# A change to a kernel

A Trainium2 kernel in Tile for eight cores. Each change is traced through the code before it is run; then its result is given, and at the end why.

## The inputs

From the reference program:

~~~python
kernel_name = 'mk_prb_d1_jaxref_r4_b32457'
~~~

The reference program's inputs, by name, type and shape, before any split over the cores:

~~~text
L0_attn_x: bfloat16 [4, 1024, 256]
L0_attn_Wq: bfloat16 [256, 256]
L0_attn_Wk: bfloat16 [256, 64]
L0_attn_Wv: bfloat16 [256, 64]
L0_attn_Wo: bfloat16 [256, 256]
L0_ffn_router_weight: bfloat16 [16, 256]
L0_ffn_router_bias: bfloat16 [16]
L0_ffn_w_gate: bfloat16 [16, 128, 256]
L0_ffn_w_up: bfloat16 [16, 128, 256]
L0_ffn_w_down: bfloat16 [16, 256, 128]
~~~

## The kernel

This version passes the check below.

~~~python
import concourse.bass as bass
import concourse.tile as tile
from concourse import mybir
from concourse.libnrt import (
    PhysicalAddress,
    get_dma_mask_from_physical,
    logical_to_physical_core_id,
)
BF = mybir.dt.bfloat16
F32 = mybir.dt.float32
ACTF = mybir.ActivationFunctionType
ALU = mybir.AluOpType
ENG = mybir.EngineType
AX = mybir.AxisListType
N_RANKS = 8
NJ = 4
NG = 4
NE = 16
def input_shard_spec():
    return {"L0_attn_x": (("core_a", "core_b"), "hbm", None)}
def _phys(arm, rank):
    first = arm.logical - arm.logical % N_RANKS
    return logical_to_physical_core_id(first + rank, arm.node_id_4 & 1, trn_type="TRN2")
def _send(tcc, arm, to_rank, sem, pairs):
    me, to = arm.pa.phys, _phys(arm, to_rank)
    mask = get_dma_mask_from_physical(me, to)
    pa = PhysicalAddress.from_phys(to)
    engines = [e for e in range(16) if mask >> e & 1]
    per = len(engines) // len(pairs)
    transfers = []
    for k, (src, dst) in enumerate(pairs):
        m = sum(1 << e for e in engines[k * per:(k + 1) * per])
        transfers.append(
            bass.RemoteDMATransfer(
                dma_engine_mask=m,
                srcs=[src],
                dsts=[bass.Dst(dst, rid=pa.rid, pnc=pa.pnc, write_sem=sem.sem)],
                alu_op=bass.HOSTGEN_ALU_COPY,
            )
        )
    tcc.remote_dma_fused(transfers)
def _n_engines(arm, frm, to):
    return bin(get_dma_mask_from_physical(_phys(arm, frm), _phys(arm, to))).count("1")
def kernel(tc, ins, outs):
    nc = tc.nc
    v, act, pe, pool, sp = nc.vector, nc.scalar, nc.tensor, nc.gpsimd, nc.sync
    out = outs[0]
    x_in = ins["L0_attn_x"]
    with (
        tc.sbuf_pool(name="const", bufs=1) as cp,
        tc.sbuf_pool(name="work", bufs=2) as wp,
        tc.sbuf_pool(name="prob", bufs=4) as prp,
        tc.psum_pool(name="ps_s", bufs=2) as ps_s,
        tc.psum_pool(name="ps_o", bufs=2) as ps_o,
        tc.psum_pool(name="ps_m", bufs=2) as ps_m,
        tc.tile_pool(name="dram", bufs=1, space=bass.MemoryType.DRAM) as dp,
    ):
        x_sb = cp.tile([128, NJ, 256], BF, name="x_sb")
        kvx = cp.tile([128, 2560], BF, name="kvx")
        kvo = cp.tile([128, 2560], BF, name="kvo")
        gath = cp.tile([128, NJ, N_RANKS, 256], BF, name="gath")
        for h in range(2):
            sp.dma_start(
                out=x_sb[64 * h:64 * h + 64],
                in_=x_in[0].rearrange("(p j) h -> p j h", j=NJ)[64 * h:64 * h + 64],
            )
        wk_sb = cp.tile([128, 2, 64], BF, name="wk_sb")
        wv_sb = cp.tile([128, 2, 64], BF, name="wv_sb")
        wq_sb = cp.tile([128, 2, 256], BF, name="wq_sb")
        act.dma_start(out=wk_sb[:], in_=ins["L0_attn_Wk"].rearrange("(c p) n -> p c n", p=128))
        act.dma_start(out=wq_sb[:], in_=ins["L0_attn_Wq"].rearrange("(c p) n -> p c n", p=128))
        act.dma_start(out=wv_sb[:], in_=ins["L0_attn_Wv"].rearrange("(c p) n -> p c n", p=128))
        rw_sb = cp.tile([NE, 256], BF, name="rw_sb")
        sp.dma_start(out=rw_sb[:], in_=ins["L0_ffn_router_weight"][:, :])
        bias_b = cp.tile([128, NE], BF, name="bias_b")
        sp.dma_start(out=bias_b[:], in_=ins["L0_ffn_router_bias"][:].partition_broadcast(128))
        wo_p = cp.tile([128, NG, 256], BF, name="wo_p")
        pool.memset(wo_p[:], 0.0)
        wg_n = cp.tile([128, NE, 256], BF, name="wg_n")
        wu_n = cp.tile([128, NE, 256], BF, name="wu_n")
        wd_n = cp.tile([128, NE, 2, 128], BF, name="wd_n")
        for q in range(4):
            es = slice(4 * q, 4 * q + 4)
            sp.dma_start(out=wg_n[:, es, :], in_=ins["L0_ffn_w_gate"][es].rearrange("e i h -> i e h"))
            sp.dma_start(out=wu_n[:, es, :], in_=ins["L0_ffn_w_up"][es].rearrange("e i h -> i e h"))
        for q in range(4):
            es = slice(4 * q, 4 * q + 4)
            for c in range(2):
                sp.dma_start(out=wd_n[:, es, c, :],
                             in_=ins["L0_ffn_w_down"][es, 128 * c:128 * c + 128, :].rearrange("e p i -> p e i"))
        wo_v = ins["L0_attn_Wo"].rearrange("(g h d) n -> h d g n", g=NG, h=4)
        for h in range(4):
            sp.dma_start(out=wo_p[32 * h:32 * h + 16, :, :], in_=wo_v[h])
        ident = cp.tile([128, 128], BF, name="ident")
        pool.memset(ident[:], 0.0)
        pool.affine_select(out=ident[:], in_=ident[:], compare_op=ALU.not_equal, fill=1.0,
                           base=0, pattern=[[-1, 128]], channel_multiplier=1)
        ones = cp.tile([128, 128], BF, name="ones")
        pool.memset(ones[:], 1.0)
        sel = cp.tile([128, 4], BF, name="sel")
        pool.memset(sel[:], 0.0)
        pool.affine_select(out=sel[:], in_=sel[:], compare_op=ALU.not_equal, fill=1.0,
                           base=-16, pattern=[[-32, 4]], channel_multiplier=1)
        wk_p = cp.tile([128, 2, NG, 4, 32], BF, name="wk_p")
        wq_p = cp.tile([128, 2, NG, 4, 32], BF, name="wq_p")
        pool.memset(wk_p[:], 0.0)
        pool.memset(wq_p[:], 0.0)
        v_own = kvo[:, 2048:].rearrange("p (j g d) -> p j g d", j=4, g=NG)
        pool.memset(kvo[:, 2048:], 1.0)
        for c in range(2):
            pool.tensor_copy(
                wk_p[:, c, :, :, 0:16],
                wk_sb[:, c, :].rearrange("p (g d) -> p g d", g=NG).unsqueeze(2).to_broadcast([128, NG, 4, 16]))
        for c in range(2):
            pool.tensor_copy(
                wq_p[:, c, :, :, 0:16].rearrange("p g h d -> p (g h) d"),
                wq_sb[:, c, :].rearrange("p (a d) -> p a d", d=16))
        st = cp.tile([128, NJ, 6], F32, name="st")
        mv = cp.tile([128, NJ, 2], F32, name="mv")
        for j in range(NJ):
            v.bn_stats(st[:, j, :], x_sb[:, j, :])
            v.bn_aggr(mv[:, j, :], st[:, j, :])
        std = cp.tile([128, NJ], F32, name="std")
        eps = cp.tile([128, 1], F32, name="eps")
        v.memset(eps[:], 1e-5)
        act.activation(std[:], mv[:, :, 1], ACTF.Sqrt, bias=eps[:, 0:1])
        rstd = cp.tile([128, NJ], F32, name="rstd")
        v.reciprocal(rstd[:], std[:])
        xn = cp.tile([128, NJ, 256], BF, name="xn")
        for j in range(NJ):
            v.tensor_scalar(xn[:, j, :], x_sb[:, j, :], mv[:, j, 0:1], rstd[:, j:j + 1],
                            op0=ALU.subtract, op1=ALU.mult)
        xnT = cp.tile([128, 2, 512], BF, name="xnT")
        pt = ps_m.tile([128, 2, 512], BF, name="pt", tag="m")
        for j in range(NJ):
            for c in range(2):
                pe.transpose(pt[:, c, 128 * j:128 * j + 128], xn[:, j, 128 * c:128 * c + 128], ident[:])
        v.tensor_copy(xnT[:, 0], pt[:, 0])
        act.copy(xnT[:, 1], pt[:, 1])
        qT = cp.tile([128, NG, 512], BF, name="qT")
        for g in range(NG):
            kp = ps_o.tile([128, 512], F32, name="kp", tag="o")
            for c in range(2):
                pe.matmul(kp[:], lhsT=wk_p[:, c, g].rearrange("p h d -> p (h d)"), rhs=xnT[:, c, :],
                          start=c == 0, stop=c == 1)
            act.copy(kvo[:, 512 * g:512 * g + 512], kp[:])
            qp = ps_m.tile([128, 512], F32, name="qp", tag="m")
            for c in range(2):
                pe.matmul(qp[:], lhsT=wq_p[:, c, g].rearrange("p h d -> p (h d)"), rhs=xnT[:, c, :],
                          start=c == 0, stop=c == 1)
            v.tensor_copy(qT[:, g, :], qp[:])
        vp = ps_o.tile([128, 4, 64], F32, name="vp", tag="o")
        for j in range(NJ):
            for c in range(2):
                pe.matmul(vp[:, j, :], lhsT=xnT[:, c, 128 * j:128 * j + 128], rhs=wv_sb[:, c, :],
                          start=c == 0, stop=c == 1)
        v.tensor_copy(v_own[:, :, :, 0:16], vp[:].rearrange("p j (g d) -> p j g d", g=NG))
        with tc.collective(replica_groups=[list(range(N_RANKS))], shared_outs=[kvx[:], gath[:]], sems=1 + NJ) as tcc:
            for arm in tc.SwitchCoreId([ENG.Pool], n=256):
                me = arm.logical % N_RANKS
                _send(tcc, arm, me ^ 1, tcc.sems[0],
                      [(kvo[:], kvx[:])])
            tcc.wait_inc(tcc.sems[0], 16, acquire=[kvx[:]])
            xT = cp.tile([128, 2, 512], BF, name="xT")
            rwT = cp.tile([128, 2, NE], BF, name="rwT")
            comb = cp.tile([128, NJ, NE], BF, name="comb")
            combT = cp.tile([NE, 512], BF, name="combT")
            cb = cp.tile([128, NE, 512], BF, name="cb")
            scr = dp.tile([NE, 512], BF, name="scr")
            def router_a():
                p1 = ps_m.tile([128, 2, 512], BF, name="p1", tag="m")
                for j in range(NJ):
                    for c in range(2):
                        pe.transpose(p1[:, c, 128 * j:128 * j + 128], x_sb[:, j, 128 * c:128 * c + 128], ident[:])
                v.tensor_copy(xT[:], p1[:])
                p2 = ps_m.tile([128, 2, NE], BF, name="p2", tag="m")
                for c in range(2):
                    pe.transpose(p2[:, c, :], rw_sb[:, 128 * c:128 * c + 128], ident[0:NE, 0:NE])
                v.tensor_copy(rwT[:], p2[:])
            def router_b():
                lp = ps_m.tile([128, NJ + 1, NE], F32, name="lp", tag="m")
                for j in range(NJ):
                    for c in range(2):
                        pe.matmul(lp[:, j, :], lhsT=xT[:, c, 128 * j:128 * j + 128], rhs=rwT[:, c, :],
                                  start=c == 0, stop=c == 1)
                for c in range(2):
                    pe.matmul(lp[:, NJ, :], lhsT=ones[:], rhs=rwT[:, c, :], start=c == 0, stop=c == 1)
                sh = [128, NJ, NE]
                cs = cp.tile([128, NE], F32, name="cs")
                v.tensor_copy(cs[:], lp[:, NJ, :])
                t1 = cp.tile(sh, F32, name="t1")
                v.tensor_tensor(t1[:], cs[:].unsqueeze(1).to_broadcast(sh), mv[:, :, 0:1].to_broadcast(sh), op=ALU.mult)
                t2 = cp.tile(sh, F32, name="t2")
                v.tensor_tensor(t2[:], lp[:, 0:NJ, :], t1[:], op=ALU.subtract)
                t3 = cp.tile(sh, F32, name="t3")
                v.tensor_tensor(t3[:], t2[:], rstd[:].unsqueeze(2).to_broadcast(sh), op=ALU.mult)
                th = cp.tile(sh, F32, name="th")
                act.activation(th[:], t3[:], ACTF.Tanh, scale=0.5)
                sc = cp.tile(sh, F32, name="sc")
                v.tensor_scalar(sc[:], th[:], 0.5, 0.5, op0=ALU.mult, op1=ALU.add)
                s = cp.tile(sh, F32, name="s")
                v.tensor_tensor(s[:], sc[:], bias_b[:].unsqueeze(1).to_broadcast(sh), op=ALU.add)
                s4 = s[:].rearrange("p j (g k) -> p (j g) k", k=4)
                pr = cp.tile([128, 16, 6], F32, name="pr")
                v.tensor_tensor(pr[:, :, 0:2], s4[:, :, 0:2], s4[:, :, 2:4], op=ALU.add)
                v.tensor_tensor(pr[:, :, 2:4], s4[:, :, 0:4:2], s4[:, :, 1:4:2], op=ALU.add)
                v.tensor_tensor(pr[:, :, 4:5], s4[:, :, 0:1], s4[:, :, 3:4], op=ALU.add)
                v.tensor_tensor(pr[:, :, 5:6], s4[:, :, 1:2], s4[:, :, 2:3], op=ALU.add)
                gs = cp.tile([128, NJ, 4], F32, name="gs")
                v.tensor_reduce(gs[:].rearrange("p j g -> p (j g)"), pr[:], axis=AX.X, op=ALU.max)
                sh4 = [128, NJ, 4, 4]
                other = gs[:].unsqueeze(2).to_broadcast(sh4)
                this = gs[:].unsqueeze(3).to_broadcast(sh4)
                c1 = cp.tile(sh4, F32, name="c1")
                v.tensor_tensor(c1[:], other, this, op=ALU.is_gt)
                c2 = cp.tile(sh4, F32, name="c2")
                v.tensor_tensor(c2[:], other, this, op=ALU.is_equal)
                v.tensor_tensor(c2[:], c2[:], tri[:].unsqueeze(1).to_broadcast(sh4), op=ALU.mult)
                v.tensor_tensor(c1[:], c1[:], c2[:], op=ALU.add)
                bt = cp.tile([128, NJ * 4], F32, name="bt")
                v.tensor_reduce(bt[:], c1[:].rearrange("p j g k -> p (j g) k"), axis=AX.X, op=ALU.add)
                gm = cp.tile([128, NJ * 4], F32, name="gm")
                v.tensor_scalar(gm[:], bt[:], 1.5, None, op0=ALU.is_lt)
                pen = cp.tile([128, NJ * 4], F32, name="pen")
                v.tensor_scalar(pen[:], gm[:], 1.0, 1e9, op0=ALU.subtract, op1=ALU.mult)
                mk = cp.tile([128, 16, 4], F32, name="mk")
                v.tensor_tensor(mk[:], s4, gm[:].unsqueeze(2).to_broadcast([128, 16, 4]), op=ALU.mult)
                v.tensor_tensor(mk[:], mk[:], pen[:].unsqueeze(2).to_broadcast([128, 16, 4]), op=ALU.add)
                mkj = mk[:].rearrange("p (j g) k -> p j (g k)", j=NJ)
                m8 = cp.tile([128, NJ, 8], F32, name="m8")
                rp = cp.tile([128, NJ, NE], F32, name="rp")
                for j in range(NJ):
                    v.max(m8[:, j, :], mkj[:, j, :])
                v.tensor_copy(m8[:, :, 4:8], m8[:, :, 0:1].to_broadcast([128, NJ, 4]))
                for j in range(NJ):
                    v.match_replace(rp[:, j, :], m8[:, j, :], mkj[:, j, :], -3e38)
                pk = cp.tile([128, NJ, NE], F32, name="pk")
                v.tensor_scalar(pk[:], rp[:], -1e38, None, op0=ALU.is_lt)
                ws = cp.tile([128, NJ, NE], F32, name="ws")
                v.tensor_tensor(ws[:], sc[:], pk[:], op=ALU.mult)
                wsum = cp.tile([128, NJ], F32, name="wsum")
                v.tensor_reduce(wsum[:], ws[:], axis=AX.X, op=ALU.add)
                v.tensor_scalar(wsum[:], wsum[:], 1e-20, 0.8, op0=ALU.add, op1=ALU.mult)
                wr = cp.tile([128, NJ], F32, name="wr")
                v.reciprocal(wr[:], wsum[:])
                v.tensor_tensor(comb[:], ws[:], wr[:].unsqueeze(2).to_broadcast(sh), op=ALU.mult)
            def router_c():
                p3 = ps_m.tile([NE, 512], BF, name="p3", tag="m")
                for j in range(NJ):
                    pe.transpose(p3[:, 128 * j:128 * j + 128], comb[:, j, :], ident[:])
                v.tensor_copy(combT[:], p3[:])
                sp.dma_start(out=scr[:], in_=combT[:])
                for q in range(4):
                    sp.dma_start(out=cb[:, 4 * q:4 * q + 4, :],
                                 in_=scr[4 * q:4 * q + 4, :].partition_broadcast(128))
            tri = cp.tile([128, 4, 4], F32, name="tri")
            pool.memset(tri[:], 1.0)
            pool.affine_select(out=tri[:], in_=tri[:], compare_op=ALU.is_gt, fill=0.0,
                               base=0, pattern=[[1, 4], [-1, 4]], channel_multiplier=0)
            wguT = cp.tile([128, NE, 4, 128], BF, name="wguT")
            wdT = cp.tile([128, NE, 2, 128], BF, name="wdT")
            def tr_gu(q):
                p = ps_m.tile([128, 2, 4, 128], BF, name="ptg", tag="m")
                for e2 in range(2):
                    e = 2 * q + e2
                    for c in range(2):
                        pe.transpose(p[:, e2, c, :], wg_n[:, e, 128 * c:128 * c + 128], ident[:])
                    for c in range(2):
                        pe.transpose(p[:, e2, 2 + c, :], wu_n[:, e, 128 * c:128 * c + 128], ident[:])
                v.tensor_copy(wguT[:, 2 * q:2 * q + 2], p[:])
            def tr_d(q):
                p = ps_m.tile([128, 4, 2, 128], BF, name="ptd", tag="m")
                for e4 in range(4):
                    for c in range(2):
                        pe.transpose(p[:, e4, c, :], wd_n[:, 4 * q + e4, c, :], ident[:])
                v.tensor_copy(wdT[:, 4 * q:4 * q + 4], p[:])
            hT = cp.tile([128, NE, 512], BF, name="hT")
            def expert(e):
                gp = ps_m.tile([128, 512], F32, name="gp", tag="m")
                for c in range(2):
                    pe.matmul(gp[:], lhsT=wguT[:, e, c, :], rhs=xnT[:, c, :], start=c == 0, stop=c == 1)
                th = wp.tile([128, 512], F32, name="thx")
                act.activation(th[:], gp[:], ACTF.Tanh, scale=0.5)
                up = ps_m.tile([128, 512], F32, name="up", tag="m")
                for c in range(2):
                    pe.matmul(up[:], lhsT=wguT[:, e, 2 + c, :], rhs=xnT[:, c, :], start=c == 0, stop=c == 1)
                a1 = wp.tile([128, 512], BF, name="a1")
                v.scalar_tensor_tensor(a1[:], th[:], 1.0, gp[:], op0=ALU.add, op1=ALU.mult)
                a2 = wp.tile([128, 512], BF, name="a2")
                v.tensor_tensor(a2[:], a1[:], up[:], op=ALU.mult)
                pool.tensor_tensor(hT[:, e, :], a2[:], cb[:, e, :], op=ALU.mult)
            on = cp.tile([128, NJ, NG, 128], BF, name="on")
            def post(j, ot):
                osb = wp.tile([128, NG, 128], BF, name="osb")
                v.tensor_copy(osb[:], ot[:])
                sm = ps_m.tile([128, 16], F32, name="sm", tag="m")
                for g in range(NG):
                    pe.matmul(sm[:, 4 * g:4 * g + 4], lhsT=osb[:, g, :], rhs=sel[:], start=True, stop=True)
                r = wp.tile([128, 16, 32], BF, name="r")
                rr = wp.tile([128, 16], F32, name="rr")
                v.reciprocal(rr[:], sm[:])
                v.tensor_copy(r[:], rr[:].unsqueeze(2).to_broadcast([128, 16, 32]))
                rb = ps_m.tile([128, NG, 128], F32, name="rb", tag="m")
                for g in range(NG):
                    pe.matmul(rb[:, g, :], lhsT=r[:, 4 * g:4 * g + 4, :].rearrange("p a b -> p (a b)"), rhs=ident[:],
                              start=True, stop=True)
                v.tensor_tensor(on[:, j], osb[:], rb[:], op=ALU.mult)
            def finish(j):
                y = ps_m.tile([128, 256], F32, name="y", tag="m")
                for e in range(NE):
                    pe.matmul(y[:], lhsT=hT[:, e, 128 * j:128 * j + 128], rhs=wdT[:, e].rearrange("p c i -> p (c i)"),
                              start=e == 0, stop=False)
                for g in range(NG):
                    pe.matmul(y[:], lhsT=on[:, j, g, :], rhs=wo_p[:, g, :], start=False, stop=g == NG - 1)
                ob = wp.tile([128, 256], BF, name="ob")
                v.tensor_tensor(ob[:], y[:], x_sb[:, j, :], op=ALU.add)
                for arm in tc.SwitchCoreId([ENG.Pool, ENG.SP], n=256):
                    me = arm.logical % N_RANKS
                    if me:
                        _send(tcc, arm, 0, tcc.sems[1 + j], [(ob[:], gath[:, j, me, :])])
                    else:
                        total = sum(_n_engines(arm, r, 0) for r in range(1, N_RANKS))
                        tcc.wait_inc(tcc.sems[1 + j], total, acquire=[gath[:, j]])
                        o_v = out.rearrange("b (s p j) h -> p (b s) j h", s=2, j=NJ)
                        sp.dma_start(out=o_v[:, 0, j, :], in_=ob[:])
                        sp.dma_start(out=o_v[:, 1:N_RANKS, j, :], in_=gath[:, j, 1:N_RANKS, :])
            tasks = {}
            def at(i, f, *a):
                tasks.setdefault(i, []).append((f, a))
            at(0, router_a)
            at(1, router_b)
            at(3, router_c)
            for q in range(8):
                at(4 + q, tr_gu, q)
            for q in range(4):
                at(12 + q, tr_d, q)
            for e in range(NE):
                at(14 + (e * 5) // 2, expert, e)
            for j in range(3):
                at(54 + 3 * j, finish, j)
            it = 0
            pend = None
            def av(pr_t, ot, j, s, g, hp):
                kv = kvo if s == 0 else kvx
                vv = kv[:, 2048:].rearrange("p (j g d) -> p j g d", j=4, g=NG)
                for c in range(4):
                    for h2 in range(2):
                        h = 2 * hp + h2
                        pe.matmul(ot[32 * h:32 * h + 32, g, :], lhsT=vv[:, c, g, :], rhs=pr_t[:, h2, c, :],
                                  start=(s == 0 and g == 0 and c == 0), stop=(s == 1 and g == NG - 1 and c == 3),
                                  skip_group_check=True)
            for j in range(NJ):
                ot = ps_o.tile([128, NG, 128], F32, name="ot", tag="o")
                for s in range(2):
                    for g in range(NG):
                        for hp in range(2):
                            kv = kvo if s == 0 else kvx
                            sc_t = ps_s.tile([128, 2, 4, 128], F32, name="sc_t", tag="s")
                            for c in range(4):
                                for h2 in range(2):
                                    h = 2 * hp + h2
                                    pe.matmul(sc_t[:, h2, c, :],
                                              lhsT=kv[32 * h:32 * h + 32, 512 * g + 128 * c:512 * g + 128 * c + 128],
                                              rhs=qT[32 * h:32 * h + 32, g, 128 * j:128 * j + 128],
                                              start=True, stop=True)
                            if pend is not None:
                                av(*pend)
                            pr_t = prp.tile([128, 2, 4, 128], BF, name="pr_t")
                            act.activation(pr_t[:].rearrange("p a b c -> p (a b c)"),
                                           sc_t[:].rearrange("p a b c -> p (a b c)"), ACTF.Exp, scale=0.25)
                            pend = (pr_t, ot, j, s, g, hp)
                            for f, a in tasks.get(it, []):
                                f(*a)
                            it += 1
                av(*pend)
                pend = None
                post(j, ot)
            finish(3)
~~~

## The check

Each version is built for the chip and then run in the instruction-level simulator with its race detector on. The run must end, and the outputs must be finite and agree with the reference within bounds. A version can fail by a data race, a semaphore race, a deadlock, NaN or inf, wrong values, a read of memory that it has not written, or a refusal by the build. The simulator fills memory that was never written with NaN and refuses most reads of bytes that still belong to an earlier tile. Tile gives a tile its slot at its first write; tiles of one tag take their slots in the order in which the code first writes them, while other ready work may be reordered; a deadlock over slots is found when the kernel is built.

## Change 1, to the kernel above

~~~diff
--- before.py
+++ after.py
@@ -47,35 +47,32 @@
     out = outs[0]
     x_in = ins["L0_attn_x"]
     with (
+        tc.manual_schedule(),
         tc.sbuf_pool(name="const", bufs=1) as cp,
         tc.sbuf_pool(name="work", bufs=2) as wp,
-        tc.sbuf_pool(name="prob", bufs=4) as prp,
-        tc.psum_pool(name="ps_s", bufs=2) as ps_s,
-        tc.psum_pool(name="ps_o", bufs=2) as ps_o,
-        tc.psum_pool(name="ps_m", bufs=2) as ps_m,
+        tc.sbuf_pool(name="prob", bufs=26) as prp,
+        tc.psum_pool(name="ps_s", bufs=3) as ps_s,
+        tc.psum_pool(name="ps_a", bufs=1) as ps_a,
+        tc.psum_pool(name="ps_b", bufs=1) as ps_b,
         tc.tile_pool(name="dram", bufs=1, space=bass.MemoryType.DRAM) as dp,
     ):
         x_sb = cp.tile([128, NJ, 256], BF, name="x_sb")
         kvx = cp.tile([128, 2560], BF, name="kvx")
         kvo = cp.tile([128, 2560], BF, name="kvo")
         gath = cp.tile([128, NJ, N_RANKS, 256], BF, name="gath")
-        for h in range(2):
-            sp.dma_start(
-                out=x_sb[64 * h:64 * h + 64],
-                in_=x_in[0].rearrange("(p j) h -> p j h", j=NJ)[64 * h:64 * h + 64],
-            )
+        x_v = x_in[0].rearrange("(p j) h -> p j h", j=NJ)
+        sp.dma_start(out=x_sb[:, 0:2], in_=x_v[:, 0:2])
+        act.dma_start(out=x_sb[:, 2:4], in_=x_v[:, 2:4])
         wk_sb = cp.tile([128, 2, 64], BF, name="wk_sb")
         wv_sb = cp.tile([128, 2, 64], BF, name="wv_sb")
         wq_sb = cp.tile([128, 2, 256], BF, name="wq_sb")
-        act.dma_start(out=wk_sb[:], in_=ins["L0_attn_Wk"].rearrange("(c p) n -> p c n", p=128))
+        sp.dma_start(out=wk_sb[:], in_=ins["L0_attn_Wk"].rearrange("(c p) n -> p c n", p=128))
         act.dma_start(out=wq_sb[:], in_=ins["L0_attn_Wq"].rearrange("(c p) n -> p c n", p=128))
-        act.dma_start(out=wv_sb[:], in_=ins["L0_attn_Wv"].rearrange("(c p) n -> p c n", p=128))
+        sp.dma_start(out=wv_sb[:], in_=ins["L0_attn_Wv"].rearrange("(c p) n -> p c n", p=128))
         rw_sb = cp.tile([NE, 256], BF, name="rw_sb")
         sp.dma_start(out=rw_sb[:], in_=ins["L0_ffn_router_weight"][:, :])
         bias_b = cp.tile([128, NE], BF, name="bias_b")
         sp.dma_start(out=bias_b[:], in_=ins["L0_ffn_router_bias"][:].partition_broadcast(128))
-        wo_p = cp.tile([128, NG, 256], BF, name="wo_p")
-        pool.memset(wo_p[:], 0.0)
         wg_n = cp.tile([128, NE, 256], BF, name="wg_n")
         wu_n = cp.tile([128, NE, 256], BF, name="wu_n")
         wd_n = cp.tile([128, NE, 2, 128], BF, name="wd_n")
@@ -88,79 +85,103 @@
             for c in range(2):
                 sp.dma_start(out=wd_n[:, es, c, :],
                              in_=ins["L0_ffn_w_down"][es, 128 * c:128 * c + 128, :].rearrange("e p i -> p e i"))
-        wo_v = ins["L0_attn_Wo"].rearrange("(g h d) n -> h d g n", g=NG, h=4)
-        for h in range(4):
-            sp.dma_start(out=wo_p[32 * h:32 * h + 16, :, :], in_=wo_v[h])
+        warm = cp.tile([128, 512], BF, name="warm")
+        v.memset(warm[:], 0.0)
+        tick = cp.tile([128, 1], F32, name="tick")
+        eps = cp.tile([128, 1], F32, name="eps")
+        v.memset(eps[:], 1e-5)
+        act.activation(tick[:], eps[:], ACTF.Sqrt)
+        wmp = ps_s.tile([128, 2, 512], F32, name="wmp", tag="s")
+        for i in range(12):
+            pe.matmul(wmp[:, i % 2, :], lhsT=warm[:, 0:128], rhs=warm[:], start=True, stop=True)
         ident = cp.tile([128, 128], BF, name="ident")
         pool.memset(ident[:], 0.0)
         pool.affine_select(out=ident[:], in_=ident[:], compare_op=ALU.not_equal, fill=1.0,
                            base=0, pattern=[[-1, 128]], channel_multiplier=1)
+        wk_p = cp.tile([128, 2, NG, 4, 32], BF, name="wk_p")
+        wq_p = cp.tile([128, 2, NG, 4, 32], BF, name="wq_p")
+        pool.memset(wk_p[:], 0.0)
+        pool.memset(wq_p[:], 0.0)
+        for g in range(NG):
+            pool.tensor_copy(
+                wk_p[:, :, g, :, 0:16],
+                wk_sb[:, :, 16 * g:16 * g + 16].unsqueeze(2).to_broadcast([128, 2, 4, 16]))
+            pool.tensor_copy(
+                wq_p[:, :, g, :, 0:16], wq_sb[:, :, 64 * g:64 * g + 64].rearrange("p c (h d) -> p c h d", d=16))
+            if g == 0:
+                st = cp.tile([128, NJ, 6], F32, name="st")
+                mv = cp.tile([128, NJ, 2], F32, name="mv")
+                std = cp.tile([128, NJ], F32, name="std")
+                rstd = cp.tile([128, NJ], F32, name="rstd")
+                xn = cp.tile([128, NJ, 256], BF, name="xn")
+                for jj in (0, 2):
+                    for j in (jj, jj + 1):
+                        v.bn_stats(st[:, j, :], x_sb[:, j, :])
+                    for j in (jj, jj + 1):
+                        v.bn_aggr(mv[:, j, :], st[:, j, :])
+                act.activation(std[:], mv[:, :, 1], ACTF.Sqrt, bias=eps[:, 0:1])
+                v.reciprocal(rstd[:], std[:])
+                act.activation(tick[:], eps[:], ACTF.Exp)
+                for j in range(NJ):
+                    (pool if j == 3 else v).tensor_scalar(
+                        xn[:, j, :], x_sb[:, j, :], mv[:, j, 0:1], rstd[:, j:j + 1],
+                        op0=ALU.subtract, op1=ALU.mult)
+        v_own = kvo[:, 2048:].rearrange("p (j g d) -> p j g d", j=4, g=NG)
+        pool.memset(kvo[:, 2048:], 1.0)
         ones = cp.tile([128, 128], BF, name="ones")
         pool.memset(ones[:], 1.0)
         sel = cp.tile([128, 4], BF, name="sel")
         pool.memset(sel[:], 0.0)
         pool.affine_select(out=sel[:], in_=sel[:], compare_op=ALU.not_equal, fill=1.0,
                            base=-16, pattern=[[-32, 4]], channel_multiplier=1)
-        wk_p = cp.tile([128, 2, NG, 4, 32], BF, name="wk_p")
-        wq_p = cp.tile([128, 2, NG, 4, 32], BF, name="wq_p")
-        pool.memset(wk_p[:], 0.0)
-        pool.memset(wq_p[:], 0.0)
-        v_own = kvo[:, 2048:].rearrange("p (j g d) -> p j g d", j=4, g=NG)
-        pool.memset(kvo[:, 2048:], 1.0)
-        for c in range(2):
-            pool.tensor_copy(
-                wk_p[:, c, :, :, 0:16],
-                wk_sb[:, c, :].rearrange("p (g d) -> p g d", g=NG).unsqueeze(2).to_broadcast([128, NG, 4, 16]))
-        for c in range(2):
-            pool.tensor_copy(
-                wq_p[:, c, :, :, 0:16].rearrange("p g h d -> p (g h) d"),
-                wq_sb[:, c, :].rearrange("p (a d) -> p a d", d=16))
-        st = cp.tile([128, NJ, 6], F32, name="st")
-        mv = cp.tile([128, NJ, 2], F32, name="mv")
-        for j in range(NJ):
-            v.bn_stats(st[:, j, :], x_sb[:, j, :])
-            v.bn_aggr(mv[:, j, :], st[:, j, :])
-        std = cp.tile([128, NJ], F32, name="std")
-        eps = cp.tile([128, 1], F32, name="eps")
-        v.memset(eps[:], 1e-5)
-        act.activation(std[:], mv[:, :, 1], ACTF.Sqrt, bias=eps[:, 0:1])
-        rstd = cp.tile([128, NJ], F32, name="rstd")
-        v.reciprocal(rstd[:], std[:])
-        xn = cp.tile([128, NJ, 256], BF, name="xn")
-        for j in range(NJ):
-            v.tensor_scalar(xn[:, j, :], x_sb[:, j, :], mv[:, j, 0:1], rstd[:, j:j + 1],
-                            op0=ALU.subtract, op1=ALU.mult)
+        tri = cp.tile([128, 4, 4], F32, name="tri")
+        pool.memset(tri[:], 1.0)
+        pool.affine_select(out=tri[:], in_=tri[:], compare_op=ALU.is_gt, fill=0.0,
+                           base=0, pattern=[[1, 4], [-1, 4]], channel_multiplier=0)
+        wo_p = cp.tile([128, NG, 256], BF, name="wo_p")
+        pool.memset(wo_p[:], 0.0)
+        wo_v = ins["L0_attn_Wo"].rearrange("(g h d) n -> h d g n", g=NG, h=4)
+        for h in range(4):
+            sp.dma_start(out=wo_p[32 * h:32 * h + 16, :, :], in_=wo_v[h])
         xnT = cp.tile([128, 2, 512], BF, name="xnT")
-        pt = ps_m.tile([128, 2, 512], BF, name="pt", tag="m")
+        pts = [ps.tile([128, 512], BF, name="pt", tag="m") for ps in (ps_a, ps_b)]
         for j in range(NJ):
             for c in range(2):
-                pe.transpose(pt[:, c, 128 * j:128 * j + 128], xn[:, j, 128 * c:128 * c + 128], ident[:])
-        v.tensor_copy(xnT[:, 0], pt[:, 0])
-        act.copy(xnT[:, 1], pt[:, 1])
+                pe.transpose(pts[c][:, 128 * j:128 * j + 128], xn[:, j, 128 * c:128 * c + 128], ident[:])
+        v.tensor_copy(xnT[:, 0], pts[0][:])
+        act.copy(xnT[:, 1], pts[1][:])
         qT = cp.tile([128, NG, 512], BF, name="qT")
-        for g in range(NG):
-            kp = ps_o.tile([128, 512], F32, name="kp", tag="o")
-            for c in range(2):
-                pe.matmul(kp[:], lhsT=wk_p[:, c, g].rearrange("p h d -> p (h d)"), rhs=xnT[:, c, :],
-                          start=c == 0, stop=c == 1)
-            act.copy(kvo[:, 512 * g:512 * g + 512], kp[:])
-            qp = ps_m.tile([128, 512], F32, name="qp", tag="m")
-            for c in range(2):
-                pe.matmul(qp[:], lhsT=wq_p[:, c, g].rearrange("p h d -> p (h d)"), rhs=xnT[:, c, :],
-                          start=c == 0, stop=c == 1)
-            v.tensor_copy(qT[:, g, :], qp[:])
-        vp = ps_o.tile([128, 4, 64], F32, name="vp", tag="o")
-        for j in range(NJ):
-            for c in range(2):
-                pe.matmul(vp[:, j, :], lhsT=xnT[:, c, 128 * j:128 * j + 128], rhs=wv_sb[:, c, :],
-                          start=c == 0, stop=c == 1)
-        v.tensor_copy(v_own[:, :, :, 0:16], vp[:].rearrange("p j (g d) -> p j g d", g=NG))
+        def project(g, kp, qp, eng_k):
+            for w_p, o in ((wk_p, kp), (wq_p, qp)):
+                for c in range(2):
+                    pe.matmul(o, lhsT=w_p[:, c, g].rearrange("p h d -> p (h d)"), rhs=xnT[:, c, :],
+                              start=c == 0, stop=c == 1)
+            if eng_k is act:
+                act.copy(kvo[:, 512 * g:512 * g + 512], kp)
+            else:
+                v.tensor_copy(kvo[:, 512 * g:512 * g + 512], kp)
+            v.tensor_copy(qT[:, g, :], qp)
+        def project_m(g, eng_k=None):
+            kp = ps_a.tile([128, 512], F32, name="kp", tag="m")
+            qp = ps_b.tile([128, 512], F32, name="qp", tag="m")
+            project(g, kp[:], qp[:], eng_k)
+        kq = ps_s.tile([128, 2, 512], F32, name="kq", tag="s")
+        project(0, kq[:, 0], kq[:, 1], act)
+        def project_v():
+            vp = ps_a.tile([128, 4, 64], F32, name="vp", tag="m")
+            for j in range(NJ):
+                for c in range(2):
+                    pe.matmul(vp[:, j, :], lhsT=xnT[:, c, 128 * j:128 * j + 128], rhs=wv_sb[:, c, :],
+                              start=c == 0, stop=c == 1)
+            v.tensor_copy(v_own[:, :, :, 0:16], vp[:].rearrange("p j (g d) -> p j g d", g=NG))
         with tc.collective(replica_groups=[list(range(N_RANKS))], shared_outs=[kvx[:], gath[:]], sems=1 + NJ) as tcc:
-            for arm in tc.SwitchCoreId([ENG.Pool], n=256):
-                me = arm.logical % N_RANKS
-                _send(tcc, arm, me ^ 1, tcc.sems[0],
-                      [(kvo[:], kvx[:])])
-            tcc.wait_inc(tcc.sems[0], 16, acquire=[kvx[:]])
+            def send_kv():
+                for arm in tc.SwitchCoreId([ENG.Pool], n=256):
+                    me = arm.logical % N_RANKS
+                    _send(tcc, arm, me ^ 1, tcc.sems[0],
+                          [(kvo[:], kvx[:])])
+            def recv_kv():
+                tcc.wait_inc(tcc.sems[0], 16, acquire=[kvx[:]])
             xT = cp.tile([128, 2, 512], BF, name="xT")
             rwT = cp.tile([128, 2, NE], BF, name="rwT")
             comb = cp.tile([128, NJ, NE], BF, name="comb")
@@ -168,17 +189,17 @@
             cb = cp.tile([128, NE, 512], BF, name="cb")
             scr = dp.tile([NE, 512], BF, name="scr")
             def router_a():
-                p1 = ps_m.tile([128, 2, 512], BF, name="p1", tag="m")
+                p1 = ps_a.tile([128, 2, 512], BF, name="p1", tag="m")
                 for j in range(NJ):
                     for c in range(2):
                         pe.transpose(p1[:, c, 128 * j:128 * j + 128], x_sb[:, j, 128 * c:128 * c + 128], ident[:])
                 v.tensor_copy(xT[:], p1[:])
-                p2 = ps_m.tile([128, 2, NE], BF, name="p2", tag="m")
+                p2 = ps_b.tile([128, 2, NE], BF, name="p2", tag="m")
                 for c in range(2):
                     pe.transpose(p2[:, c, :], rw_sb[:, 128 * c:128 * c + 128], ident[0:NE, 0:NE])
                 v.tensor_copy(rwT[:], p2[:])
             def router_b():
-                lp = ps_m.tile([128, NJ + 1, NE], F32, name="lp", tag="m")
+                lp = ps_b.tile([128, NJ + 1, NE], F32, name="lp", tag="m")
                 for j in range(NJ):
                     for c in range(2):
                         pe.matmul(lp[:, j, :], lhsT=xT[:, c, 128 * j:128 * j + 128], rhs=rwT[:, c, :],
@@ -245,7 +266,7 @@
                 v.reciprocal(wr[:], wsum[:])
                 v.tensor_tensor(comb[:], ws[:], wr[:].unsqueeze(2).to_broadcast(sh), op=ALU.mult)
             def router_c():
-                p3 = ps_m.tile([NE, 512], BF, name="p3", tag="m")
+                p3 = ps_b.tile([NE, 512], BF, name="p3", tag="m")
                 for j in range(NJ):
                     pe.transpose(p3[:, 128 * j:128 * j + 128], comb[:, j, :], ident[:])
                 v.tensor_copy(combT[:], p3[:])
@@ -253,14 +274,10 @@
                 for q in range(4):
                     sp.dma_start(out=cb[:, 4 * q:4 * q + 4, :],
                                  in_=scr[4 * q:4 * q + 4, :].partition_broadcast(128))
-            tri = cp.tile([128, 4, 4], F32, name="tri")
-            pool.memset(tri[:], 1.0)
-            pool.affine_select(out=tri[:], in_=tri[:], compare_op=ALU.is_gt, fill=0.0,
-                               base=0, pattern=[[1, 4], [-1, 4]], channel_multiplier=0)
             wguT = cp.tile([128, NE, 4, 128], BF, name="wguT")
             wdT = cp.tile([128, NE, 2, 128], BF, name="wdT")
-            def tr_gu(q):
-                p = ps_m.tile([128, 2, 4, 128], BF, name="ptg", tag="m")
+            def tr_gu(q, ps):
+                p = ps.tile([128, 2, 4, 128], BF, name="ptg", tag="m")
                 for e2 in range(2):
                     e = 2 * q + e2
                     for c in range(2):
@@ -268,52 +285,83 @@
                     for c in range(2):
                         pe.transpose(p[:, e2, 2 + c, :], wu_n[:, e, 128 * c:128 * c + 128], ident[:])
                 v.tensor_copy(wguT[:, 2 * q:2 * q + 2], p[:])
-            def tr_d(q):
-                p = ps_m.tile([128, 4, 2, 128], BF, name="ptd", tag="m")
+            def tr_d(q, ps):
+                p = ps.tile([128, 4, 2, 128], BF, name="ptd", tag="m")
                 for e4 in range(4):
                     for c in range(2):
                         pe.transpose(p[:, e4, c, :], wd_n[:, 4 * q + e4, c, :], ident[:])
                 v.tensor_copy(wdT[:, 4 * q:4 * q + 4], p[:])
             hT = cp.tile([128, NE, 512], BF, name="hT")
+            mid = []
             def expert(e):
-                gp = ps_m.tile([128, 512], F32, name="gp", tag="m")
+                gp = ps_a.tile([128, 512], F32, name="gp", tag="m")
                 for c in range(2):
                     pe.matmul(gp[:], lhsT=wguT[:, e, c, :], rhs=xnT[:, c, :], start=c == 0, stop=c == 1)
-                th = wp.tile([128, 512], F32, name="thx")
-                act.activation(th[:], gp[:], ACTF.Tanh, scale=0.5)
-                up = ps_m.tile([128, 512], F32, name="up", tag="m")
+                up = ps_b.tile([128, 512], F32, name="up", tag="m")
                 for c in range(2):
                     pe.matmul(up[:], lhsT=wguT[:, e, 2 + c, :], rhs=xnT[:, c, :], start=c == 0, stop=c == 1)
-                a1 = wp.tile([128, 512], BF, name="a1")
-                v.scalar_tensor_tensor(a1[:], th[:], 1.0, gp[:], op0=ALU.add, op1=ALU.mult)
-                a2 = wp.tile([128, 512], BF, name="a2")
-                v.tensor_tensor(a2[:], a1[:], up[:], op=ALU.mult)
-                pool.tensor_tensor(hT[:, e, :], a2[:], cb[:, e, :], op=ALU.mult)
+                uc = wp.tile([128, 512], BF, name="uc")
+                v.tensor_tensor(uc[:], up[:], cb[:, e, :], op=ALU.mult)
+                def rest():
+                    th = wp.tile([128, 512], F32, name="thx")
+                    act.activation(th[:], gp[:], ACTF.Tanh, scale=0.5)
+                    a1 = wp.tile([128, 512], BF, name="a1")
+                    v.scalar_tensor_tensor(a1[:], th[:], 1.0, gp[:], op0=ALU.add, op1=ALU.mult)
+                    pool.tensor_tensor(hT[:, e, :], a1[:], uc[:], op=ALU.mult)
+                mid.append(rest)
             on = cp.tile([128, NJ, NG, 128], BF, name="on")
-            def post(j, ot):
-                osb = wp.tile([128, NG, 128], BF, name="osb")
-                v.tensor_copy(osb[:], ot[:])
-                sm = ps_m.tile([128, 16], F32, name="sm", tag="m")
-                for g in range(NG):
-                    pe.matmul(sm[:, 4 * g:4 * g + 4], lhsT=osb[:, g, :], rhs=sel[:], start=True, stop=True)
-                r = wp.tile([128, 16, 32], BF, name="r")
-                rr = wp.tile([128, 16], F32, name="rr")
-                v.reciprocal(rr[:], sm[:])
-                v.tensor_copy(r[:], rr[:].unsqueeze(2).to_broadcast([128, 16, 32]))
-                rb = ps_m.tile([128, NG, 128], F32, name="rb", tag="m")
-                for g in range(NG):
-                    pe.matmul(rb[:, g, :], lhsT=r[:, 4 * g:4 * g + 4, :].rearrange("p a b -> p (a b)"), rhs=ident[:],
-                              start=True, stop=True)
-                v.tensor_tensor(on[:, j], osb[:], rb[:], op=ALU.mult)
-            def finish(j):
-                y = ps_m.tile([128, 256], F32, name="y", tag="m")
-                for e in range(NE):
-                    pe.matmul(y[:], lhsT=hT[:, e, 128 * j:128 * j + 128], rhs=wdT[:, e].rearrange("p c i -> p (c i)"),
-                              start=e == 0, stop=False)
-                for g in range(NG):
-                    pe.matmul(y[:], lhsT=on[:, j, g, :], rhs=wo_p[:, g, :], start=False, stop=g == NG - 1)
-                ob = wp.tile([128, 256], BF, name="ob")
-                v.tensor_tensor(ob[:], y[:], x_sb[:, j, :], op=ALU.add)
+            osb = cp.tile([128, NJ, NG, 128], BF, name="osb")
+            probs = {}
+            ots = {}
+            def av(j, g, sides=(0, 1)):
+                if sides[0] == 0:
+                    ots[j, g] = ps_b.tile([128, 128], F32, name="ot", tag="m")
+                ot = ots[j, g]
+                for s in sides:
+                    kv = kvo if s == 0 else kvx
+                    vv = kv[:, 2048:].rearrange("p (j g d) -> p j g d", j=4, g=NG)
+                    for c in range(4):
+                        for h in range(4):
+                            pe.matmul(ot[32 * h:32 * h + 32, :], lhsT=vv[:, c, g, :],
+                                      rhs=probs[j, s, g][h // 2][:, h % 2, c, :],
+                                      start=s == 0 and c == 0, stop=s == 1 and c == 3, skip_group_check=True)
+                if sides[-1] == 1:
+                    v.tensor_copy(osb[:, j, g, :], ot[:])
+            rrs = {}
+            def post_a(j, gs):
+                sm = ps_b.tile([128, 16], F32, name="sm", tag="m")
+                for g in gs:
+                    pe.matmul(sm[:, 4 * g:4 * g + 4], lhsT=osb[:, j, g, :], rhs=sel[:], start=True, stop=True)
+                rr = wp.tile([128, 16], BF, name="rr")
+                with nc.allow_low_precision("the normalizer is rounded as the probabilities are"):
+                    v.reciprocal(rr[:, 4 * gs[0]:4 * gs[-1] + 4], sm[:, 4 * gs[0]:4 * gs[-1] + 4])
+                rrs[j] = rr
+            def post_b(j, gs):
+                rr = rrs[j]
+                rb = ps_b.tile([128, NG, 128], F32, name="rb", tag="m")
+                for g in gs:
+                    for h in range(4):
+                        pe.matmul(rb[32 * h:32 * h + 32, g, :],
+                                  lhsT=rr[:, 4 * g + h:4 * g + h + 1].to_broadcast([128, 32]),
+                                  rhs=ident[:], start=True, stop=True)
+                sl = slice(gs[0], gs[-1] + 1)
+                v.tensor_tensor(on[:, j, sl], osb[:, j, sl], rb[:, sl], op=ALU.mult)
+            ys = {}
+            def y_ffn(j, lo, hi):
+                if lo == 0:
+                    ys[j] = ps_a.tile([128, 256], F32, name="y", tag="m")
+                for e in range(lo, hi):
+                    pe.matmul(ys[j][:], lhsT=hT[:, e, 128 * j:128 * j + 128],
+                              rhs=wdT[:, e].rearrange("p c i -> p (c i)"), start=e == 0, stop=False)
+            def y_attn(j, gs):
+                for g in gs:
+                    pe.matmul(ys[j][:], lhsT=on[:, j, g, :], rhs=wo_p[:, g, :], start=False, stop=g == NG - 1)
+                if gs[-1] == NG - 1:
+                    ob = wp.tile([128, 256], BF, name="ob")
+                    v.tensor_tensor(ob[:], ys[j][:], x_sb[:, j, :], op=ALU.add)
+                    ys[j] = ob
+            def emit(j):
+                ob = ys[j]
                 for arm in tc.SwitchCoreId([ENG.Pool, ENG.SP], n=256):
                     me = arm.logical % N_RANKS
                     if me:
@@ -324,55 +372,89 @@
                         o_v = out.rearrange("b (s p j) h -> p (b s) j h", s=2, j=NJ)
                         sp.dma_start(out=o_v[:, 0, j, :], in_=ob[:])
                         sp.dma_start(out=o_v[:, 1:N_RANKS, j, :], in_=gath[:, j, 1:N_RANKS, :])
+            pairs = [(0, 0, g) for g in range(NG)] + [(1, 0, g) for g in range(NG)]
+            pairs += [(0, 1, g) for g in range(NG)] + [(1, 1, g) for g in range(NG)]
+            pairs += [(j, s, g) for j in (2, 3) for g in range(NG) for s in range(2)]
+            def scores(i):
+                j, s, g = pairs[i]
+                kv = kvo if s == 0 else kvx
+                t = [ps_s.tile([128, 2, 4, 128], F32, name="sc_t", tag="s") for _ in range(2)]
+                for c in range(4):
+                    for h in range(4):
+                        pe.matmul(t[h // 2][:, h % 2, c, :],
+                                  lhsT=kv[32 * h:32 * h + 32, 512 * g + 128 * c:512 * g + 128 * c + 128],
+                                  rhs=qT[32 * h:32 * h + 32, g, 128 * j:128 * j + 128],
+                                  start=True, stop=True)
+                return t
             tasks = {}
             def at(i, f, *a):
                 tasks.setdefault(i, []).append((f, a))
-            at(0, router_a)
-            at(1, router_b)
-            at(3, router_c)
-            for q in range(8):
-                at(4 + q, tr_gu, q)
+            ALL = (0, 1, 2, 3)
+            at(-1, project_m, 1, act)
+            at(0, project_m, 2)
+            at(1, project_m, 3)
+            at(2, project_v)
+            at(2, send_kv)
+            at(2, router_a)
+            at(3, router_b)
             for q in range(4):
-                at(12 + q, tr_d, q)
-            for e in range(NE):
-                at(14 + (e * 5) // 2, expert, e)
-            for j in range(3):
-                at(54 + 3 * j, finish, j)
-            it = 0
-            pend = None
-            def av(pr_t, ot, j, s, g, hp):
-                kv = kvo if s == 0 else kvx
-                vv = kv[:, 2048:].rearrange("p (j g d) -> p j g d", j=4, g=NG)
-                for c in range(4):
-                    for h2 in range(2):
-                        h = 2 * hp + h2
-                        pe.matmul(ot[32 * h:32 * h + 32, g, :], lhsT=vv[:, c, g, :], rhs=pr_t[:, h2, c, :],
-                                  start=(s == 0 and g == 0 and c == 0), stop=(s == 1 and g == NG - 1 and c == 3),
-                                  skip_group_check=True)
-            for j in range(NJ):
-                ot = ps_o.tile([128, NG, 128], F32, name="ot", tag="o")
-                for s in range(2):
-                    for g in range(NG):
-                        for hp in range(2):
-                            kv = kvo if s == 0 else kvx
-                            sc_t = ps_s.tile([128, 2, 4, 128], F32, name="sc_t", tag="s")
-                            for c in range(4):
-                                for h2 in range(2):
-                                    h = 2 * hp + h2
-                                    pe.matmul(sc_t[:, h2, c, :],
-                                              lhsT=kv[32 * h:32 * h + 32, 512 * g + 128 * c:512 * g + 128 * c + 128],
-                                              rhs=qT[32 * h:32 * h + 32, g, 128 * j:128 * j + 128],
-                                              start=True, stop=True)
-                            if pend is not None:
-                                av(*pend)
-                            pr_t = prp.tile([128, 2, 4, 128], BF, name="pr_t")
-                            act.activation(pr_t[:].rearrange("p a b c -> p (a b c)"),
-                                           sc_t[:].rearrange("p a b c -> p (a b c)"), ACTF.Exp, scale=0.25)
-                            pend = (pr_t, ot, j, s, g, hp)
-                            for f, a in tasks.get(it, []):
-                                f(*a)
-                            it += 1
-                av(*pend)
-                pend = None
-                post(j, ot)
-            finish(3)
+                at(3 + q, tr_gu, 2 * q, ps_a)
+                at(3 + q, tr_gu, 2 * q + 1, ps_b)
+            at(5, router_c)
+            at(7, tr_d, 0, ps_a)
+            at(7, tr_d, 1, ps_b)
+            at(7, recv_kv)
+            at(8, tr_d, 2, ps_a)
+            at(8, tr_d, 3, ps_b)
+            for g in range(NG):
+                at(9 + g, av, 0, g)
+                at(13 + g, av, 1, g)
+                at(18 + 2 * g, av, 2, g)
+                if g < 3:
+                    at(26 + 2 * g, av, 3, g)
+            for e, i in enumerate([6, 7, 8, 9, 10, 11, 12, 13, 14, 15, 16, 17, 18, 19, 20, 21]):
+                at(i, expert, e)
+            at(14, post_a, 0, ALL)
+            at(15, post_b, 0, ALL)
+            at(17, post_a, 1, ALL)
+            at(18, post_b, 1, ALL)
+            for j in range(2):
+                at(22 + 2 * j, y_ffn, j, 0, 8)
+                at(23 + 2 * j, y_ffn, j, 8, 16)
+                at(23 + 2 * j, y_attn, j, ALL)
+                at(24 + 2 * j, emit, j)
+            at(25, post_a, 2, ALL)
+            at(26, post_b, 2, ALL)
+            at(27, y_ffn, 2, 0, 8)
+            at(28, y_ffn, 2, 8, 16)
+            at(28, y_attn, 2, ALL)
+            at(29, emit, 2)
+            at(29, y_ffn, 3, 0, 8)
+            at(30, y_ffn, 3, 8, 16)
+            at(31, post_a, 3, (0, 1, 2))
+            at(31, post_b, 3, (0, 1, 2))
+            at(31, y_attn, 3, (0, 1, 2))
+            at(31, av, 3, 3, (0,))
+            cur = scores(0)
+            for f, a in tasks.get(-1, []):
+                f(*a)
+            for i in range(32):
+                nxt = scores(i + 1) if i < 31 else None
+                probs[pairs[i]] = []
+                for k in range(2):
+                    p = prp.tile([128, 2, 4, 128], BF, name="pr_t")
+                    act.activation(p[:].rearrange("p a b c -> p (a b c)"),
+                                   cur[k][:].rearrange("p a b c -> p (a b c)"), ACTF.Exp, scale=0.25)
+                    probs[pairs[i]].append(p)
+                    if k == 0:
+                        for f in mid:
+                            f()
+                        mid.clear()
+                cur = nxt
+                for f, a in tasks.get(i, []):
+                    f(*a)
+            av(3, 3, (1,))
+            post_a(3, (3,))
+            post_b(3, (3,))
+            y_attn(3, (3,))
+            emit(3)
~~~

### Trace

1. The diff in its order.
 - Pools: `tc.manual_schedule()`; `prob` 4→26; `ps_s` 2→3; `ps_o`/`ps_m` become `ps_a`/`ps_b`, one buffer each.
 - Loads: `x_sb` split by `j` over SP and ACT; `wk_sb`, `wv_sb` move to SP; `wo_p` moves later.
 - Warm-up: `warm`, `tick`, `wmp` (tag `s`).
 - Padding copies per `g`; one normalization runs on Pool; `tri` moves up.
 - `pts` in two banks; projections become `project`, `project_m`, `project_v`, with `kq` in tag `s`.
 - The exchange becomes `send_kv()` and `recv_kv()`, run as tasks.
 - Router and transposes take `ps_a`/`ps_b`; `expert` defers its tail through `mid`.
 - `osb` becomes constant; `av`, `post_a`, `post_b`, `y_ffn`, `y_attn`, `emit` replace `post`/`finish`.
 - `pairs` reorders the attention, `scores(i + 1)` runs one step ahead, and the task table is new.

2. PSUM space. `sc_t` is 2·4·128·4 = 4096 bytes, two banks; three slots make six. `ps_a` and `ps_b` add one bank each, for eight. `p1`, `ptg` and `ptd` are 2048 bytes, one bank. The sum fits exactly.

3. SBUF space. The large constants (`x_sb`, `kvx`, `kvo`, `gath`, weights, `cb`, `wguT`, `wdT`, `hT`, `on`, `osb`, `warm`, `xn` and the like) add to about 140,000 bytes per partition, and the small router and statistics tiles to about 4,300. `work` holds 2·(1024+2048+1024+32+512) = 9,280 and `prob` 26·2048 = 53,248. The total is near 206,850. The Trainium skill's SBUF page gives about 208 KiB usable, 212,992 bytes, so it fits.

4. Do three `s` slots lock up? `wmp` takes slot 0, `kq` slot 1, `scores(0)` slots 2 and 0. `scores(1)` takes slot 1, whose readers are the `kq` copies, and slot 2, which needs the first Exp of step 0. That Exp sits on ACT and needs only `scores(0)`, not `scores(1)`. In a middle trip `scores(i+1)` likewise needs the second Exp of step i-1 and the first of step i. PE waits on ACT and ACT waits on earlier PE work; no cycle appears among the engines.

5. Does an open `ps_a` tile block a later one? `expert` leaves `gp` open until `rest()`, which runs after the first Exp of the next step, ahead of that step's tasks. Within a step the expert is registered after `tr_gu` and `tr_d`. Expert 15 is at 21 and `y_ffn(0)` at 22, after its `rest()`. `ys[j]` spans 22–23, 24–25, 27–28 and 29–end without overlap. Closed.

6. Are probabilities present when `av` reads them? `av(0, g)` at 9+g needs pairs g and 8+g; `av(1, g)` at 13+g needs 4+g and 12+g; `av(2, g)` at 18+2g needs 16+2g and 17+2g; `av(3, g)` at 26+2g needs 24+2g and 25+2g. Live tiles peak at 20 in step 9, under 26. `av(3, 3, (0,))` uses pair 30 and the later call pair 31, with no `ps_b` tile between. All are in order.

7. Bank hazards. In `scores` each `h` writes `t[h // 2][:, h % 2]`, 2048 bytes, so each row tile has its own bank, as the skill's PSUM page requires. In `av` the column tiles share one bank in separate quadrants, and `start` at `c==0` clears only that quadrant. Closed.

8. Low precision and layout. `rr` in BF is covered by `nc.allow_low_precision`. `rb` with a broadcast `rr` column against `ident` gives rr[n] on 32 rows, the same value as the old `r`. For `j=3` only the slices written in `sm`, `rr` and `rb` are read.

9. Who writes `kvo` before `send_kv`? `project(0)`, then `project_m` 1, 2, 3 at -1, 0, 1, and `project_v` registered before `send_kv` at 2. The ones fill is earlier on Pool. Complete before the send.

10. Who orders the first read of `kvx`? Its bytes come only from the partner's remote transfer; the ordering line is `tcc.wait_inc(tcc.sems[0], 16, acquire=[kvx[:]])` in `recv_kv`, registered as `at(7, recv_kv)`. `pairs` has four entries (0,0,g), four (1,0,g), then (0,1,g); `pairs[8]` is (0,1,0), with s=1. `kv = kvo if s == 0 else kvx` therefore makes `scores(8)` read `kvx[32h:32h+32, 0:512]`.

11. When is `scores(8)` issued? The loop begins each trip with `nxt = scores(i + 1) if i < 31 else None` and runs the tasks at its end. Trip 6 issues `scores(7)`, still `kvo`. Trip 7 issues `scores(8)`, 16 matmuls on `kvx`, then the Exps of pair 7, then the tasks of 7 including `recv_kv`. The matmuls precede the acquire in the code. `scores(9)` in trip 8 is behind it.

12. Does anything else cover those 16 matmuls? Dependencies come from earlier accesses; before trip 7 no local instruction writes `kvx`, and `send_kv` writes it on the partner core only. The acquire is traced later, so it can wait for the matmuls but cannot hold them back. In the old code the wait stood directly after the send, ahead of every score. PE's slot waits concern this core's ACT and say nothing of the partner's DMA. The skill's DMA page makes the full completion semaphore the only evidence that data landed, and nothing on PE waits for it here. Five trips lie between `send_kv` and the read, so the bytes may often have landed, yet no edge proves it.

13. Remaining places. `emit` waits on core 0 for sends the other cores make without needing core 0, since the pair exchange precedes it; no cycle. `gath[:, j]` keeps its acquire.

14. Weighing. The unordered read of `kvx` by `scores(8)` against the partner's remote write is present on every schedule that keeps the printed order. The race detector should report it even if the bytes landed. If the transfer were late, the same read would meet unwritten bytes, a less certain form that depends on timing. A data race is the forecast.

Verdict before the run: it fails with a data race (chance of passing: 5 in 100).

### Result

The version read memory that it had not written, or went out of bounds.

~~~text
concourse.bass_interp.WorkerFailure: Worker process crashed during simulation: 1 (exit code 1), 2 (exit code 1), 3 (exit code 1), 4 (exit code 1), 5 (exit code 1), 6 (exit code 1), 7 (exit code 1), 8 (exit code 1)
Worker 1 raised RuntimeError: Attempt to read data for sbuf tensor kvx_117 (id: 7) accessed memory that's uninitialized
(The other workers' errors are in this exception's `raised`, and on stderr.)
~~~

## Trying a fix

Step 11 found this fault: the sbuf tensor `kvx_117` in Worker 1's message is `kvx`, read by `scores(8)` in trip 7 before the tasks of 7 run `recv_kv`. The repair must declare the acquire earlier; the tasks of trip 6 are the last place ahead of that read.

~~~diff
--- before.py
+++ after.py
@@ -404,5 +404,5 @@
             at(7, tr_d, 0, ps_a)
             at(7, tr_d, 1, ps_b)
-            at(7, recv_kv)
+            at(6, recv_kv)
             at(8, tr_d, 2, ps_a)
             at(8, tr_d, 3, ps_b)
~~~

The acquire now precedes `scores(8)`, so every local read of `kvx` waits for the full 16. The partner's send, issued in the tasks of 2, needs no `kvx`, so no cycle arises. No tile, slot or byte is added. The first run stopped at this read, so the later `av`, `post_b` and `emit` schedule has not been tested; a hidden fault there is the remaining risk, though the traced orders of probabilities and PSUM tiles hold. Chance of passing: 82 in 100.

The patched version passed the check.

The run confirms that the kernel passes the check with the acquire declared in the tasks of 6; the patched version was not run on a chip. The patch cures the fault: every read of `kvx` now comes after the declaration. It keeps the whole change apart from one task's place. Registering `recv_kv` right after `send_kv` at 2 should serve equally, since the declaration holds no engine.

## Why change 1 failed

By the settled rules of the collective, `wait_inc` here holds no engine; this core's later reads and writes of the buffers in `acquire=` wait for the count. Before the change the declaration stood directly after the send, ahead of every score, and so protected them all.

A chip could be harmed: only the full completion count shows that the data landed, so the matmuls could use stale bytes.

The trace in hindsight. Steps 10 to 12 found the right read and the misplaced acquire. The error is in the ranking of step 14, which put the race first and called unwritten bytes "a less certain form". It leaned on step 12: "Five trips lie between `send_kv` and the read, so the bytes may often have landed". That was assumed, not traced. `send_kv` runs at the end of trip 2 and the read is issued at the start of trip 7, so four whole trips, 3 to 6, lie between. Step 12 also says of the acquire that "it can wait for the matmuls"; the declaration itself executes nothing, so no engine waits at it, and the step is right that it cannot hold the matmuls back.

Nothing in those trips makes PE wait for the partner, and `kvx` has no earlier contents: no memset, no local load. A read that runs ahead of its sole writer meets the stated rule on unwritten memory directly, so that outcome deserved at least equal weight. The printed code does not fix the transfer's arrival time; the message shows that at least Worker 1 read before it. The patched version passed, so no second fault stood behind this one in the check.

To carry over. When scores are issued one step ahead, compare the trip that issues the first read of a remotely written buffer with the place of its `wait_inc`, since `acquire=` guards only later accesses. If that buffer has no other writer, weigh an uninitialized read as heavily as a race.
